# A change to a kernel

A Trainium2 kernel in raw Bass. Each change is traced through the code before it is run; then its result is given, and at the end why.

## The inputs

The reference program's inputs, by name, type and shape:

~~~text
x: float32 [8, 128, 256]
ctx_512: float32 [8, 128, 64]
L0_attn_Wq: float32 [256, 256]
L0_attn_bq: float32 [256]
L0_attn_Wk: float32 [256, 256]
L0_attn_bk: float32 [256]
L0_attn_Wv: float32 [256, 256]
L0_attn_bv: float32 [256]
L0_attn_Wo: float32 [256, 256]
L0_attn_bo: float32 [256]
L0_ffn_gate_w: float32 [8, 256]
L0_ffn_W: float32 [256, 256]
L0_ffn_atoms: float32 [64, 2048]
L0_ffn_expert_atom_weights: float32 [8, 64]
L0_ffn_importance: float32 [8, 2048]
L0_ffn_mask_idx: int32 [2048]
L1_attn_Wq: float32 [256, 256]
L1_attn_Wk: float32 [64, 256]
L1_attn_Wv: float32 [64, 256]
L1_attn_Wo: float32 [256, 256]
L1_xattn_Wq: float32 [256, 256]
L1_xattn_Wkv_expand: float32 [512, 64]
L1_xattn_Wout: float32 [256, 256]
L1_ffn_gate_w: float32 [256, 32]
L1_ffn_w_gate: float32 [32, 256, 176]
L1_ffn_w_up: float32 [32, 256, 176]
L1_ffn_w_down: float32 [32, 176, 256]
L1_ffn_sw_gate: float32 [256, 352]
L1_ffn_sw_up: float32 [256, 352]
L1_ffn_sw_down: float32 [352, 256]
~~~

## The kernel

This version passes the check below. Parts that the changes do not touch are left out, as marked.

~~~python
from contextlib import ExitStack
import numpy as np
import concourse.bass as bass
from concourse import mybir
F32 = mybir.dt.float32
F32R = mybir.dt.float32r
BF16 = mybir.dt.bfloat16
I32 = mybir.dt.int32
U32 = mybir.dt.uint32
ALU = mybir.AluOpType
ACT = mybir.ActivationFunctionType
AX = mybir.AxisListType
B, S, D = 8, 128, 256
KT = D // 128
CTX = 64
EPS = 1e-5
MASKED = -1e30
E0, ATOMS, NS = 8, 64, 2048
# ... lines 19 to 23 left out
LOW = 18
# ... lines 25 to 34 left out
        self.name, self.causal, self.scale = name, causal, scale
        self.wide = wide
        self.own_kv, self.project, self.rope, self.bias, self.out = own_kv, project, rope, bias, out
# ... lines 38 to 57 left out
def wait_apart(T, eng, sem, value):
    eng.wait_ge(sem, value)
    eng.sem_inc(T.passed, 1)
# ... lines 61 to 63 left out
    def sem(self, name):
        self.sems.append(self.nc.alloc_semaphore(f"{self.prefix}_{name}"))
        return self.sems[-1]
# ... lines 67 to 72 left out
def attention(nc, cfgs, T, F):
    V = B * len(cfgs)
    FFN_AT, FFN_HOSTS = 2 * B, B // 2
    STEPS = 11
    own = [cfgs[v // B] for v in range(V)]
    n = [cfg.pairs for cfg in own]
    before = [sum(n[:v]) for v in range(V + 1)]
    place = [v if v < FFN_AT else v + FFN_HOSTS for v in range(V)]
    at_place = {p: v for v, p in enumerate(place)}
    def unit(w):
        return at_place.get(w, -1)
    def has(v):
# ... lines 85 to 90 stand in the diff
        return sum(kind(own[u]) for u in range(v + 1))
    projected = lambda cfg: cfg.project
# ... lines 93 to 97 left out
    with Stage(nc, "at") as stage, ExitStack() as ctx:
        sem = stage.sem
# ... lines 100 to 123 left out
        att_ready = sem("att_ready")
# ... lines 125 to 128 left out
        res_done = sem("res_done")
        stat_done = sem("stat_done")
        aggr_done = sem("aggr_done")
        var_done = sem("var_done")
        rstd_done = sem("rstd_done")
        ln_done = sem("ln_done")
        placed = sem("placed")
        rope_a = sem("rope_a")
# ... lines 137 to 142 stand in the diff
        v = sem("v")
        eaw_done = sem("eaw_done")
        eaw_on_pe = sem("eaw_on_pe")
# ... lines 146 to 149 left out
        m_ready = sem("m_ready")
# ... lines 151 to 153 left out
        base_used = sem("base_used")
        pair_done = sem("pair_done")
        added = sem("added")
        f_step = sem("f_step")
        f_stat = sem("f_stat")
        f_normed = sem("f_normed")
        weight_exp = sem("weight_exp")
        f_var_done = sem("f_var_done")
        f_rstd_done = sem("f_rstd_done")
# ... lines 163 to 172 stand in the diff
            if c == hosted(w) - 1 and has(soon):
                return soon, 0
# ... lines 175 to 185 left out
            return (T.vaug_wide if own[v].wide else T.vaug)[v % 3]
        @block.sync
# ... lines 188 to 193 stand in the diff
            for j in range(KT):
                sp.dma_start(F.table[j * 128 * 256:(j + 1) * 128 * 256, :].rearrange("(p r) e -> p (r e)", p=128),
                             F.m_re[:, j, :]).then_inc(zeroed, 16)
            later = later_loads(T.arrays, T)
            for dst, src in later:
# ... lines 199 to 210 stand in the diff
                if not (has(m) and own[m].project):
                    return
                if m > 0:
                    pe.wait_ge(q_ready, m)
# ... lines 215 to 220 stand in the diff
                    pe.wait_ge(ln_done, m - B + 1)
                pe.sem_inc(T.passed, 1)
                for j in range(KT):
                    last = pe.transpose(PA[:, j * 128:(j + 1) * 128], T.x_all[:, m % B, j * 128:(j + 1) * 128], T.ident[:])
# ... lines 225 to 254 left out
            def project_v(m):
# ... lines 256 to 258 left out
                if m == 0:
                    pe.wait_ge(second_loaded, 16 * len(second))
# ... lines 261 to 282 left out
            def scores(v, c, u, r):
                j = 2 * (c % 2) + u
                rows = slice(32 * j, 32 * j + 32)
                first = r == 0 and not own[v].causal
# ... lines 287 to 351 left out
            def transpose_maxima(m):
# ... lines 353 to 356 left out
                pe.transpose(PB[:, 0:128], T.nm[:, :].bitcast(F32), T.ident[:]).then_inc(nmt_done, 1)
            def values(pair):
# ... lines 359 to 363 left out
                if c == 0:
                    pe.wait_ge(v_ready, v + 1)
                    if v > 0:
                        pe.wait_ge(att_ready, v)
                for r in range(2):
                    for x in range(4):
                        if cfg.wide:
                            u, kv, slot, first = x // 2, 8 * r + 4 * c + x, 2 * r + x % 2, c == 0 and r == 0
                            quarter, at = kv % 4, kv // 4
                        else:
                            u, kv, slot, first = r, 4 * (c % 2) + 2 * r + c // 2, x, c == 0 and r == 0
# ... lines 375 to 385 left out
            def transpose_att(m):
                if not (has(m) and own[m].out):
                    return
                pe.wait_ge(att_ready, m + 1)
# ... lines 390 to 396 stand in the diff
            def project_out(m):
                if not (has(m) and own[m].out):
                    return
                pe.wait_ge(at_copied, nth(m, with_out))
                for j in range(KT):
# ... lines 402 to 418 stand in the diff
                                     F.w3[:, t, :], start=(t == 0 and u == 0), stop=(t == ST - 1), skip_group_check=True)
                last.then_inc(eq_used, 1)
            def ffn_transpose(t):
# ... lines 422 to 424 left out
                if t > 0:
                    pe.wait_ge(base_used, t)
# ... lines 427 to 439 left out
            def ffn_pair(t, q):
                p = 4 * t + q
# ... lines 442 to 451 stand in the diff
                t = tile_of(w, c)
                if w == FFN_AT - 1 and c == 2:
                    ffn_transpose(0)
                elif w == FFN_AT - 1 and c == 3:
# ... lines 456 to 464 left out
            for w, c, count in hosts:
# ... lines 466 to 490 left out
                else:
                    values(previous(w, c))
# ... lines 493 to 502 stand in the diff
                if not (has(m) and own[m].project):
                    return
                act.wait_ge(xt_done, nth(m, projected))
                last = act.activation(T.xT[:, 0:256], PA[:, 0:256], ACT.Copy)
# ... lines 507 to 534 left out
            def exponentials(pair):
# ... lines 536 to 541 left out
                for u in range(2):
                    act.wait_ge(st_done, 2 * t + u + 1)
                    act.activation(T.pt[2 * (t % 2) + u][:, :], STB[u][:, :], ACT.Exp, scale=own[v].scale).then_inc(exp_done, 1)
            def copy_pv(m):
# ... lines 546 to 548 left out
                act.activation(T.pvs[:, :], PV[:, :], ACT.Copy).then_inc(pvs_copied, 1)
# ... lines 550 to 554 left out
            def copy_att(m):
# ... lines 556 to 558 left out
                act.activation(T.atT[:], M[:, 0:256], ACT.Copy).then_inc(at_copied, 1)
            def ffn_xt(t):
# ... lines 561 to 563 left out
                if t == 0:
                    act.wait_ge(m_ready, 2)
# ... lines 566 to 589 stand in the diff
                    copy_pv(unit(w - 1))
                    copy_v(unit(w + 2), (ATTN1, CROSS0, CROSS1))
                elif count == 2:
# ... lines 593 to 602 left out
                elif c == 2:
                    copy_att(unit(w - 1))
# ... lines 605 to 610 stand in the diff
                if not has(m) or own[m] is not ATTN1:
# ... lines 612 to 614 left out
                src = PA[:, 0:320].rearrange("p (h e) -> p h e", e=d)
# ... lines 616 to 619 left out
                dve.tensor_tensor(a, src, cos, ALU.mult).then_inc(rope_a, 1)
                for lo in (0, half):
                    sin = T.rope[:, 8 + lo:8 + lo + half].unsqueeze(1).broadcast_to([128, 40, half])
                    dve.tensor_tensor(r[:, :, lo:lo + half], src[:, :, half - lo:d - lo], sin, ALU.mult).then_inc(rope_a, 1)
                dve.wait_ge(rope_a, (m - FFN_AT + 1) * 3)
# ... lines 625 to 627 left out
                dve.tensor_tensor(out, T.rope_a[:, :].rearrange("p (g j z) -> p g j z", g=5, j=4),
                                  T.rope_b[:, :].rearrange("p (g j z) -> p g j z", g=5, j=4), ALU.add).then_inc(staged, 1)
            def queries(m):
# ... lines 631 to 633 left out
                dve.tensor_tensor(T.qT[m % 3][:, 0:256].rearrange("p (a q) -> p a q", a=2), PA[:, 0:256].rearrange("p (a q) -> p a q", a=2),
                                  T.b_q[:].unsqueeze(2).broadcast_to([128, 2, 128]), ALU.add).then_inc(q_ready, 1)
            def keys(m, wide):
                if not has(m) or own[m].wide != wide:
                    return
                if not wide:
                    dve.wait_ge(t2_done, nth(m, narrow))
                    dve.tensor_tensor(T.kk[m % 3][:, 0:256].rearrange("p (e k) -> p e k", e=2), PB[:, 0:128].unsqueeze(1).broadcast_to([128, 2, 128]),
                                      T.kinds[:, 2:4].unsqueeze(2).broadcast_to([128, 2, 128]), ALU.mult).then_inc(k_ready, 1)
# ... lines 643 to 651 left out
                else:
                    shape = [128, 2, 2, 128]
                    dve.tensor_tensor(out, k.unsqueeze(2).broadcast_to(shape), T.kinds[:, 0:2].unsqueeze(1).unsqueeze(3).broadcast_to(shape),
                                      ALU.mult).then_inc(k_ready, 1)
            def value_rows(m):
                if not has(m) or own[m] is not ATTN0:
# ... lines 658 to 663 stand in the diff
                if not pair:
# ... lines 665 to 671 left out
            def split_maxima(m):
# ... lines 673 to 681 left out
                dve.tensor_tensor(nm[:, :, heads:2 * heads], T.nmf[m % 2][:, :, 0:heads], nm[:, :, 0:heads].bitcast(F32), ALU.subtract).then_inc(nm_split, 1)
            def normalise(m):
# ... lines 684 to 699 left out
                if m > 0:
                    if own[m - 1].out:
                        dve.wait_ge(at_done, nth(m - 1, with_out))
                    else:
                        dve.wait_ge(res_done, m)
                dve.tensor_tensor(att, pv[..., 0:d], rec.unsqueeze(len(shape) - 1).broadcast_to(shape), ALU.mult).then_inc(att_ready, 1)
            def residual(m):
                if not has(m):
                    return
                x = T.x_all[:, m % B, :]
                if m > 0:
# ... lines 711 to 716 stand in the diff
                    dve.wait_ge(out_done, nth(m, with_out))
                    dve.tensor_tensor(T.res[:], M[:, 0:256], x, ALU.add).then_inc(res_done, 1)
                else:
                    dve.wait_ge(att_ready, m + 1)
                    dve.tensor_tensor(T.res[:], T.att[:], x, ALU.add).then_inc(res_done, 1)
                dve.wait_ge(res_done, m + 1)
                dve.bn_stats(T.stats[:], T.res[:]).then_inc(stat_done, 1)
                wait_apart(T, dve, stat_done, m + 1)
                dve.bn_aggr(T.mv[:], T.stats[:]).then_inc(aggr_done, 1)
                dve.wait_ge(aggr_done, m + 1)
                dve.tensor_scalar(T.vare[:], T.mv[:, 1:2], EPS, None, ALU.add).then_inc(var_done, 1)
            def norm(m):
# ... lines 729 to 731 left out
                dve.tensor_scalar(T.x_all[:, m % B, :], T.res[:], T.mv[:, 0:1], T.rstd[:], ALU.subtract, ALU.mult).then_inc(ln_done, 1)
            def choose(t):
                def after(k):
                    dve.wait_ge(f_step, t * STEPS + k)
                dve.wait_ge(base_done, t + 1)
                dve.tensor_scalar(F.logit[:], M[:, 256:264], -50.0, 50.0, ALU.max, ALU.min).then_inc(f_step, 1)
                wait_apart(T, dve, f_step, t * STEPS + 1)
                dve.max(F.top[:], F.logit[:]).then_inc(f_step, 1)
                after(2)
                dve.tensor_tensor(F.wdiff[:], F.top[:, 1:2], F.top[:, 0:1], ALU.subtract).then_inc(f_step, 1)
                dve.max_index(F.topi[:], F.top[:], F.logit[:]).then_inc(f_step, 1)
                after(4)
                dve.tensor_copy(F.topf[:], F.topi[:]).then_inc(f_step, 1)
                dve.wait_ge(weight_exp, t + 1)
                dve.tensor_scalar(F.p1[:], F.wexp[:], 1.0, None, ALU.add).then_inc(f_step, 1)
                after(6)
# ... lines 748 to 798 stand in the diff
                    ffn_norm(B - 1)
            def equal_places(t):
                if t == 0:
                    dve.wait_ge(columns_ready, 2)
                if t >= EQ:
                    dve.wait_ge(eq_used, t - EQ + 1)
                dve.tensor_scalar(F.eq[t % EQ][:], F.idx16, F.col_f[:, t:t + 1], None, ALU.is_equal).then_inc(eq_ready, 1)
            def atom_weights():
                dve.wait_ge(sparse_loaded, 16 * len(sparse))
# ... lines 808 to 819 stand in the diff
                dve.reciprocal(F.imp[:], F.imp[:]).then_inc(v, 1)
# ... lines 821 to 827 stand in the diff
                    dve.wait_ge(v, steps)
                    dve.tensor_copy(F.w3[:, :, part * 8:(part + 1) * 8], imp).then_inc(v, 1)
                    steps += 1
                    if part < 2:
                        dve.wait_ge(v, steps)
                        dve.tensor_tensor(imp, imp, F.w3[:, :, part * 8:(part + 1) * 8], ALU.subtract).then_inc(v, 1)
                        steps += 1
            def entry_sums():
                dve.tensor_scalar(F.pos_hi[:], F.idx_col[:], D - 1, 8, ALU.bitwise_and, ALU.logical_shift_left).then_inc(v, 1)
# ... lines 837 to 839 left out
                dve.wait_ge(eq_used, ST)
                c = M[:, 0:ST * 24].rearrange("p (t s e) -> p t s e", s=3, e=E0)
                dve.tensor_copy(F.sum8[:], c[:, :, 2, :]).then_inc(v, 1)
                for part, n in ((1, 16), (0, 17)):
                    dve.wait_ge(v, n)
                    dve.tensor_tensor(F.sum8[:], c[:, :, part, :], F.sum8[:], ALU.add).then_inc(v, 1)
# ... lines 846 to 848 left out
            dve.wait_ge(first_loaded, 16 * len(first))
            dve.tensor_copy(T.ident_bf[:], T.ident[:])
            dve.tensor_tensor(T.b_k[:], T.b_kk[:].unsqueeze(1).broadcast_to([128, 2, 2]), T.kinds[:, 0:2].unsqueeze(2).broadcast_to([128, 2, 2]), ALU.mult).then_inc(b_k_ready, 1)
            dve.tensor_copy(T.sel[:], T.rounds[:].unsqueeze(2).broadcast_to([128, 12, 128]))
            for i, m in enumerate((T.mask_qk, T.mask_kq)):
# ... lines 854 to 860 stand in the diff
                    split_maxima(unit(w + 1))
                if c == 0:
                    norm(unit(w - 2))
                    rope(unit(w + 2))
# ... lines 865 to 873 left out
                    value_rows(unit(w + 2))
# ... lines 875 to 887 stand in the diff
        @block.gpsimd
        def _(pool):
            def stage_qk(m):
                if not has(m) or own[m] is not CROSS0:
# ... lines 892 to 901 left out
            def rstd(m):
# ... lines 903 to 905 left out
                if m > 0:
# ... lines 907 to 919 stand in the diff
            for i in range(3):
                pool.memset(T.vaug_wide[i][:], 0.0).then_inc(v_cleared, 1)
                pool.memset(T.vaug[i][:], 0.0).then_inc(v_cleared, 1)
# ... lines 923 to 930 left out
            pool.memset(T.wd[64:128, UNITS - LOW:, :, :].rearrange("p u j n -> p (u j n)"), 0.0).then_inc(T.low_cleared, 1)
            pool.wait_ge(T.low_cleared, 1)
# ... lines 933 to 943 stand in the diff
                    pool.tensor_tensor(F.rstd[:], F.vare[:], T.half[:], ALU.pow).then_inc(f_rstd_done, 1)
# ... lines 945 to 956 left out
def flat(x_all, t):
    return x_all[:, bass.ds(t, 1), :].rearrange("p a c -> p (a c)")
def ktiles(w):
    return w.rearrange("(k p) n -> p k n", p=128)
# ... lines 961 to 972 stand in the diff
            (F.atoms[:], a["L0_ffn_atoms"]), (F.idx_row[:], broadcast(a["L0_ffn_mask_idx"]))]
def later_loads(a, T):
    return [(T.rope[:], a["rope"]), (T.a1_wqkv[:, :, 0:256], ktiles(a["L1_attn_Wq"])), (T.a1_wqkv[:, :, 256:320], ktiles(a["L1_attn_Wk"])),
            (T.a1_wqkv[:, :, 320:384], ktiles(a["L1_attn_Wv"])), (T.a1_wo[:], ktiles(a["L1_attn_Wo"])),
# ... lines 977 to 981 left out
def route(nc, a, T, G, banks):
    with Stage(nc, "r") as stage, ExitStack() as ctx:
        sem = stage.sem
# ... lines 985 to 994 left out
        placed = sem("placed")
# ... lines 996 to 1009 left out
        def _(pool):
            def add_share(t):
# ... lines 1012 to 1014 left out
                pool.tensor_tensor(T.x_all[:, t, :], T.x_all[:, t, :], G.share[t % 2][:], ALU.add).then_inc(shared, 1)
            pool.memset(T.wd[64:128, 0:UNITS - LOW, :, :].rearrange("p u j n -> p (u j n)"), 0.0).then_inc(T.high_cleared, 1)
# ... lines 1017 to 1128 left out
        def _(dve):
# ... lines 1130 to 1174 left out
            src = 0
            for shift in (1, 2, 4, 8, 16):
                then(dve.tensor_tensor(G.upto[1 - src][:, 16:48], G.upto[src][:, 16:48], G.upto[src][:, 16 - shift:48 - shift], ALU.add))
                src = 1 - src
# ... lines 1179 to 1220 left out
def load_units(a, T, units, eng, sem):
    lo, hi = max(units.start - 2, 0), units.stop - 2
    at, end = lo + 2, hi + 2
    count = 2 * KT + hi - lo
    for u in range(units.start, 2):
        m = slice(u * MI, (u + 1) * MI)
        eng.dma_start(T.wgu[:, u, :, 0:MI], ktiles(a["L1_ffn_sw_gate"][:, m])).then_inc(sem, 16)
        eng.dma_start(T.wgu[:, u, :, MI:2 * MI], ktiles(a["L1_ffn_sw_up"][:, m])).then_inc(sem, 16)
        eng.dma_start(T.wd[0:MH, UNITS - 1 - u, :, :], a["L1_ffn_sw_down"][m, :].rearrange("(j p) n -> p j n", p=MH)).then_inc(sem, 16)
        count += 3
    for j in range(KT):
        rows = slice(j * 128, (j + 1) * 128)
        eng.dma_start(T.wgu[:, at:end, j, 0:MI], a["L1_ffn_w_gate"][lo:hi, rows, :].rearrange("e p m -> p e m")).then_inc(sem, 16)
        eng.dma_start(T.wgu[:, at:end, j, MI:2 * MI], a["L1_ffn_w_up"][lo:hi, rows, :].rearrange("e p m -> p e m")).then_inc(sem, 16)
    for e in range(lo, hi):
        eng.dma_start(T.wd[0:MH, UNITS - 3 - e, :, :], a["L1_ffn_w_down"][e].rearrange("(j p) n -> p j n", p=MH)).then_inc(sem, 16)
    return 16 * count
def experts(nc, a, T, G, banks):
    with Stage(nc, "e") as stage, ExitStack() as ctx:
        sem = stage.sem
# ... lines 1241 to 1379 left out
def combine(nc, T, G, out):
    with Stage(nc, "c") as stage, ExitStack() as ctx:
        sem = stage.sem
# ... lines 1383 to 1399 left out
        def _(sp):
            for t in range(0, B, 2):
                sp.dma_start(G.y[:, t, :, :], entries[t]).then_inc(loaded[t], 16)
            for t in range(B):
                sp.wait_ge(res, sums + B + 1 + t + 1)
                sp.dma_start(out[t, :, :], T.x_all[:, t, :]).then_inc(stored, 16)
            sp.wait_ge(stored, 16 * B)
        @block.vector
        def _(dve):
            done = 0
            for pair in range(B // 2):
                for k in range(TOP):
                    for t in (2 * pair, 2 * pair + 1):
# ... lines 1413 to 1416 left out
                        dve.scalar_tensor_tensor(T.x_all[:, t, :], G.y[:, t, k, :], G.w[:, t, k:k + 1], T.x_all[:, t, :],
                                                 ALU.mult, ALU.add).then_inc(res, 1)
                        done += 1
            for t in range(B):
                dve.wait_ge(res, sums)
                dve.bn_stats(G.stats[:, t, :], T.x_all[:, t, :]).then_inc(stat, 1)
            for t in range(B):
                dve.wait_ge(stat, t + 1)
                dve.bn_aggr(G.mv[:, t, :], G.stats[:, t, :]).then_inc(res, 1)
            dve.wait_ge(res, sums + B)
            dve.tensor_scalar(G.vare[:], G.mv[:, :, 1], EPS, None, ALU.add).then_inc(res, 1)
            dve.wait_ge(rstd_done, 1)
            for t in range(B):
                dve.tensor_scalar(T.x_all[:, t, :], T.x_all[:, t, :], G.mv[:, t, 0:1], G.rstd[:, t:t + 1],
                                  ALU.subtract, ALU.mult).then_inc(res, 1)
def decoder(nc, a, out):
    with ExitStack() as ctx:
        T, F, G = Tensors(), Tensors(), Tensors()
        banks = [ctx.enter_context(nc.psum_tensor(f"bank{i}", [128, 512], F32)) for i in range(8)]
        T.SB, T.STB, T.PV, T.PA, T.PB, T.M = banks[0:2], banks[2:4], banks[4], banks[5], banks[6], banks[7]
# ... lines 1437 to 1439 left out
        keep = Memory(nc, start, end - weights)
        units = Memory(nc, end - weights, end)
        T.wgu = units("wgu", [128, UNITS, KT, 2 * MI])
# ... lines 1443 to 1449 stand in the diff
        T.row, T.columns_bf = keep("row", [128, 2]), keep("columns_bf", [128, 128], BF16)
        T.spare = keep("spare", [128, SLOTS])
        T.before_bf, T.ones_bf = keep("before_bf", [128, 128], BF16), keep("ones_bf", [128, 128], BF16)
        T.f1_gate = keep("f1_gate", [128, KT, E1])
        T.rstd, T.vare = keep("rstd", [128, 1]), keep("vare", [128, 1])
        T.stats, T.mv = keep("stats", [128, 6]), keep("mv", [128, 2])
        kept = keep.at
        BF, first = BF16, keep.at
        G.xT = keep("g_xT", [128, B, D])
# ... lines 1459 to 1464 left out
        keep.at = onehots_end = max(keep.at, onehots.at)
# ... lines 1466 to 1469 left out
        G.before, G.tied = keep("g_before", [128, B, GROUPS, GROUPS]), keep("g_tied", [128, B, GROUPS, GROUPS])
        G.top, G.topi, G.topf = keep("g_top", [128, B, 8]), keep("g_topi", [128, B, 8], U32), keep("g_topf", [128, B, 8])
# ... lines 1472 to 1482 left out
        G.stats, G.mv = keep("g_stats", [128, B, 6]), keep("g_mv", [128, B, 2])
        G.vare, G.rstd = keep("g_vare", [128, B]), keep("g_rstd", [128, B])
# ... lines 1485 to 1492 left out
        G.out_rows = nc.dram_tensor("out_rows", [(ENTRIES + SLOTS) * 128, D], F32).ap()
        shared_start = middle - (UNITS - LOW) * KT * 2 * MI * 4
        shared_end = middle + (UNITS - LOW) * 2 * D * 4
# ... lines 1496 to 1507 stand in the diff
        T.wo = {"a0": T.a0_wo, "a1": T.a1_wo, "x1": T.x1_wo}
        T.f0_wg = early("f0_wg", [128, KT, 264])
        T.nm, T.nmf = at("nm", [128, 128], F32R), [at(f"nmf{i}", [128, 4, 8]) for i in range(2)]
        T.qT, T.kk = ([at(f"{n}{i}", [128, 512]) for i in range(3)] for n in ("qT", "kk"))
        T.nm1 = at("nm1", [128, 128], F32R)
        T.qs = [at(f"qs{i}", [128, 5, 128]) for i in range(2)]
        T.pt = [at(f"pt{i}", [128, 512]) for i in range(4)]
        T.vaug_wide = [at(f"vaug_wide{i}", [128, 16 * COL]) for i in range(3)]
        T.vaug = [at(f"vaug{i}", [128, 2 * (4 * COL + COL // 2)]) for i in range(3)]
        T.pvs = at("pvs", [128, 512])
        T.xT = at("xT", [128, 384])
        T.att, T.atT, T.rec, T.res, T.xb = at("att", [128, D]), at("atT", [128, D]), at("rec", [128, 32]), at("res", [128, D]), at("xb", [128, D])
        ST = NS // 128
        F.table = nc.dram_tensor("sparse_table", [D * D, E0], F32).ap()
        F.m = at("f_m", [128, KT, E0, D])
        own = Memory(nc, at.at, shared_end)
# ... lines 1524 to 1533 stand in the diff
        F.eaw, F.eawmax, F.eawsum = ff("f_eaw", [E0, ATOMS]), ff("f_eawmax", [E0, 1]), ff("f_eawsum", [E0, 1])
        F.atoms, F.eawT, F.imp = ff("f_atoms", [ATOMS, NS]), ff("f_eawT", [ATOMS, E0]), ff("f_imp", [128, ST * E0])
        F.idx_row, F.idx_col = ff("f_idx_row", [128, NS], I32), ff("f_idx_col", [128, ST], I32)
        F.col_f, F.pos_hi, F.w3 = ff("f_col_f", [128, ST]), ff("f_pos_hi", [128, ST], I32), ff("f_w3", [128, ST, 3 * E0], BF16)
        F.idx16 = ff("f_idx16", [128, NS // 2], U32)[:].bitcast(mybir.dt.uint16)
        F.eq = [ff(f"f_eq{i}", [128, NS], BF16) for i in range(EQ)]
        F.pos, F.sum8 = early("f_pos", [128, ST], I32), early("f_sum8", [128, ST, E0])
        T.arrays = a
        T.passed, T.later_loaded, T.low_loaded, T.low_cleared, T.high_loaded, T.high_cleared = (
            ctx.enter_context(nc.semaphore(n)) for n in ("passed", "later_loaded", "low_loaded", "low_cleared", "high_loaded", "high_cleared"))
# ... lines 1544 to 1547 left out
def constants():
    q, k = np.arange(128)[:, None], np.arange(128)[None, :]
    masks = np.concatenate([np.where(k > q, MASKED, 0.0), np.where(q > k, MASKED, 0.0)], 1).astype(np.float32)
    row = np.arange(128)[:, None] % 32
    kinds = np.concatenate([row // 16 == np.arange(2), row // 8 == np.arange(2)], 1).astype(np.float32)
    wide, narrow = np.arange(4), np.arange(8)
    rounds = np.concatenate([(row < 8) & (row % 4 == wide), (row < 16) & (row % 8 == narrow)], 1).astype(np.float32)
# ... lines 1555 to 1557 left out
    rope = np.concatenate([cos, cos, -sin, sin], 1).astype(np.float32)
# ... lines 1559 to 1568 left out
def layout(inputs):
# ... lines 1570 to 1573 left out
    for name in ("L0_attn_bq", "L0_attn_bk"):
        a[name] = a[name].reshape(2, 128).T
    a["importance"] = a.pop("L0_ffn_importance").reshape(E0, NS // 128, 128).transpose(2, 1, 0).reshape(128, -1)
# ... lines 1577 to 1582 stand in the diff
    from concourse.bass_utils import run_bass_kernel_spmd
    nc = bacc.Bacc("TRN2", target_bir_lowering=False, num_devices=1)
    arrays = {f"in_{k}": v for k, v in layout(inputs).items()}
# ... lines 1586 to 1589 left out
~~~

## The check

Each version is built for the chip and then run in the instruction-level simulator with its race detector on. The run must end, and the outputs must be finite and agree with the reference within bounds. A version can fail by a data race, a semaphore race, a deadlock, NaN or inf, wrong values, a read of memory that it has not written, or a refusal by the build. The simulator fills memory that was never written with NaN and refuses most reads of bytes that still belong to an earlier tile.

## Change 1, to the kernel above

~~~diff
--- before.py
+++ after.py
@@ -85,6 +85,12 @@
         return 0 <= v < V
     def hosted(w):
         return max([n[unit(p)] for p in (w, w + 1) if p in at_place] or [n[0] if w < 0 else 4])
+    def expert_bank(t, q):
+        return T.STB[q % 2] if t == 0 else (T.PV, T.STB[0], T.STB[1])[(4 * (t - 1) + q) % 3]
+    def emptied(t, q):
+        if t == 0:
+            return 2 * (q - 1)
+        return 2 * (4 * t + q - 2)
     def tile_of(w, c):
         return 2 * (w - FFN_AT) + c // 2 if FFN_AT <= w < FFN_AT + FFN_HOSTS else None
     def nth(v, kind):
@@ -137,6 +143,7 @@
         table_back = sem("table_back")
         first_loaded = sem("first_loaded")
         second_loaded = sem("second_loaded")
+        third_loaded = sem("third_loaded")
         sparse_loaded = sem("sparse_loaded")
         cleared = sem("cleared")
         zeroed = sem("zeroed")
@@ -163,10 +170,12 @@
         block = ctx.enter_context(nc.Block())
         PA, PB, M, PV = T.PA, T.PB, T.M, T.PV
         ST = NS // 128
-        EARLY = {(-2, 1): range(0, 5), (-1, 0): range(5, 10), (-1, 1): range(10, 16)}
-        EARLY_PE = {(-1, 0): range(0, 5), (-1, 1): range(5, 10), (0, 0): range(10, 16)}
-        first, second, sparse = first_loads(T.arrays, T), second_loads(T.arrays, T), sparse_loads(T.arrays, F)
+        EQUAL_AT, PER = B + 1, 3
+        first, second, third = first_loads(T.arrays, T), second_loads(T.arrays, T), third_loads(T.arrays, T)
+        sparse = sparse_loads(T.arrays, F)
         sparse_done = 18
+        def cycle(w, c):
+            return 4 * (w - EQUAL_AT) + c
         SB, STB = T.SB, T.STB
         def s_pair(w, c):
             nxt, soon = unit(w + 1), unit(w + 2)
@@ -188,6 +197,8 @@
         def _(sp):
             for dst, src in first:
                 sp.dma_start(dst, src).then_inc(first_loaded, 16)
+            for dst, src in third:
+                sp.dma_start(dst, src).then_inc(third_loaded, 16)
             for dst, src in sparse:
                 sp.dma_start(dst, src).then_inc(sparse_loaded, 16)
             sp.wait_ge(cleared, 1)
@@ -199,12 +210,11 @@
                 sp.dma_start(dst, src).then_inc(T.later_loaded, 16)
             T.later_count = 16 * len(later)
             sp.wait_ge(T.low_cleared, 1)
-            sp.wait_ge(v, sparse_done)
-            T.low_count = load_units(T.arrays, T, range(LOW), sp, T.low_loaded)
-            sp.wait_ge(placed, NS // 128 * 16)
+            sp.wait_ge(placed, ST * 16)
             for j in range(KT):
                 sp.dma_start(F.m_re[:, j, :], F.table[j * 128 * 256:(j + 1) * 128 * 256, :]
                              .rearrange("(p r) e -> p (r e)", p=128)).then_inc(table_back, 16)
+            T.low_count = load_units(T.arrays, T, range(LOW), sp, T.low_loaded)
         @block.tensor
         def _(pe):
             def transpose_x(m):
@@ -215,6 +225,8 @@
                     pe.wait_ge(v_ready, m)
                 else:
                     pe.wait_ge(first_loaded, 16 * len(first))
+                if m == 1:
+                    pe.wait_ge(third_loaded, 16 * len(third))
                 if own[m] is ATTN1:
                     pe.wait_ge(f_normed, m - FFN_AT + 1)
                 elif m >= B:
@@ -390,7 +402,7 @@
                 if m > 0:
                     pe.wait_ge(res_done, m)
                 else:
-                    pe.wait_ge(v, sparse_done)
+                    pe.wait_ge(v, 7)
                 for j in range(KT):
                     last = pe.transpose(M[:, j * 128:(j + 1) * 128], T.att[:, j * 128:(j + 1) * 128], T.ident[:])
                 last.then_inc(at_done, 1)
@@ -402,17 +414,19 @@
                     last = pe.matmul(M[:, 0:256], T.atT[:, j * 128:(j + 1) * 128], T.wo[own[m].name][:, j, :],
                                      start=(j == 0), stop=(j == KT - 1))
                 last.then_inc(out_done, 1)
+            def transpose_atoms():
+                pe.wait_ge(v, 3)
+                pe.transpose(M[0:ATOMS, 384:384 + E0], F.eaw[:], T.ident[0:E0, 0:E0]).then_inc(eaw_on_pe, 1)
             def expert_atoms():
-                pe.wait_ge(v, 3)
-                pe.transpose(PV[0:ATOMS, 128:128 + E0], F.eaw[:], T.ident[0:E0, 0:E0]).then_inc(eaw_on_pe, 1)
                 pe.wait_ge(v, 4)
                 for t in range(ST):
-                    last = pe.matmul(PV[:, t * E0:(t + 1) * E0], F.atoms[:, t * 128:(t + 1) * 128], F.eawT[:],
+                    last = pe.matmul(M[:, 384 + t * E0:384 + (t + 1) * E0], F.atoms[:, t * 128:(t + 1) * 128], F.eawT[:],
                                      start=True, stop=True)
                 last.then_inc(eaw_on_pe, 1)
             def add_equal(t):
                 if t == 0:
                     pe.wait_ge(v, 12)
+                    pe.wait_ge(res_done, B)
                 pe.wait_ge(eq_ready, t + 1)
                 for u in range(ST):
                     last = pe.matmul(M[:, u * 24:(u + 1) * 24], F.eq[t % EQ][:, u * 128:(u + 1) * 128],
@@ -442,10 +456,12 @@
                 if p == 0:
                     pe.wait_ge(exp_done, 2 * before[FFN_AT])
                     pe.wait_ge(m_ready, 2)
-                if p >= 2:
-                    pe.wait_ge(added, 2 * (p - 1))
+                if p == 4:
+                    pe.wait_ge(att_ready, FFN_AT)
+                elif p >= 2:
+                    pe.wait_ge(added, emptied(t, q))
                 for j in range(KT):
-                    last = pe.matmul(STB[q % 2][:, :], F.xT[t % 2][:, j * 128:(j + 1) * 128], F.m[:, j, 2 * q:2 * q + 2, :],
+                    last = pe.matmul(expert_bank(t, q)[:, :], F.xT[t % 2][:, j * 128:(j + 1) * 128], F.m[:, j, 2 * q:2 * q + 2, :],
                                      start=(j == 0), stop=(j == KT - 1))
                 last.then_inc(pair_done, 1)
             def ffn(w, c):
@@ -493,10 +509,13 @@
                     transpose_maxima(unit(w + 1))
                     transpose_x(unit(w + 3))
                 ffn(w, c)
-                if (w, c) == (-2, 0):
+                if (w, c) == (-1, 1):
+                    transpose_atoms()
+                if (w, c) == (0, 1):
                     expert_atoms()
-                for t in EARLY_PE.get((w, c), ()):
-                    add_equal(t)
+                for t in range(PER * (cycle(w, c) - 1), PER * cycle(w, c)):
+                    if 0 <= t < ST:
+                        add_equal(t)
         @block.scalar
         def _(act):
             def copy_xt(m):
@@ -566,24 +585,25 @@
                 if t >= 2:
                     act.wait_ge(pair_done, 4 * t - 4)
                 act.activation(F.xT[t % 2][:], M[:, 0:256], ACT.Copy).then_inc(f_xt_copied, 1)
+            def ffn_weight(t):
+                if t == B:
+                    return
+                act.wait_ge(f_step, t * STEPS + 3)
+                act.activation(F.wexp[:], F.wdiff[:], ACT.Exp).then_inc(weight_exp, 1)
             def ffn(w, c):
                 t = tile_of(w, c)
                 if w == FFN_AT - 1 and c == 3:
                     ffn_xt(0)
-                elif t is not None and c % 2 == 0:
-                    act.wait_ge(f_step, t * STEPS + 3)
-                    act.activation(F.wexp[:], F.wdiff[:], ACT.Exp).then_inc(weight_exp, 1)
-                elif t is not None:
+                elif t == 0 and c == 0:
+                    ffn_weight(0)
+                elif t is not None and c % 2 == 1:
                     ffn_xt(t + 1)
+                    ffn_weight(t + 1)
             for dst, src in second:
                 act.dma_start(dst, src).then_inc(second_loaded, 16)
             for w, c, count in hosts:
                 exponentials(t_pair(w, c))
                 ffn(w, c)
-                if (w, c) == (-2, 0):
-                    act.wait_ge(v, 1)
-                    act.activation(F.eaw[:], F.eaw[:], ACT.Exp, bias=F.eawmax[:], accum_out=F.eawsum[:]).then_inc(eaw_done, 1)
-                    act.activation(F.imp[:], F.imp[:], ACT.Exp, scale=-1.0).then_inc(eaw_done, 1)
                 if count == 2 and c == 0:
                     copy_q(unit(w + 2), True)
                     copy_q(unit(w + 2), False)
@@ -605,6 +625,10 @@
                 else:
                     copy_maxima(unit(w + 1))
                     copy_xt(unit(w + 3))
+                if (w, c) == (-1, 0):
+                    act.wait_ge(v, 1)
+                    act.activation(F.eaw[:], F.eaw[:], ACT.Exp, bias=F.eawmax[:], accum_out=F.eawsum[:]).then_inc(eaw_done, 1)
+                    act.activation(F.imp[:], F.imp[:], ACT.Exp, scale=-1.0).then_inc(eaw_done, 1)
         @block.vector
         def _(dve):
             def rope(m):
@@ -658,6 +682,8 @@
                     return
                 if m < 3:
                     dve.wait_ge(v_ones, 6)
+                if m == 0:
+                    dve.wait_ge(second_loaded, 16 * len(second))
                 dve.wait_ge(vproj_done, m + 1)
                 dve.tensor_tensor(own[m].values(vaug(m))[..., 0:own[m].d], own[m].kv_heads(PA[:, 0:256]), own[m].kv_heads(T.b_v[:]), ALU.add).then_inc(v_ready, 1)
             def maxima(pair):
@@ -711,6 +737,8 @@
                     wait_apart(T, dve, ln_done, m)
                 if own[m].out:
                     if own[m].bias:
+                        if m == 0:
+                            dve.wait_ge(third_loaded, 16 * len(third))
                         dve.tensor_tensor(T.xb[:], x, T.b_o[:], ALU.add).then_inc(bias_done, 1)
                         dve.wait_ge(bias_done, nth(m, biased))
                         x = T.xb[:]
@@ -748,51 +776,57 @@
                 dve.reciprocal(F.p0[:], F.p1[:]).then_inc(f_step, 1)
                 after(7)
                 dve.tensor_tensor(F.p1[:], F.p0[:], F.wexp[:], ALU.mult).then_inc(f_step, 1)
-                dve.tensor_scalar(F.rw[:], T.iota[:, 0:E0], F.topf[:, 0:1], F.p0[:], ALU.is_equal, ALU.mult).then_inc(f_step, 1)
+                dve.tensor_scalar(F.rw[t % 2][:], T.iota[:, 0:E0], F.topf[:, 0:1], F.p0[:], ALU.is_equal, ALU.mult).then_inc(f_step, 1)
                 after(9)
                 dve.tensor_scalar(F.rw1[:], T.iota[:, 0:E0], F.topf[:, 1:2], F.p1[:], ALU.is_equal, ALU.mult).then_inc(f_step, 1)
                 after(10)
-                dve.tensor_tensor(F.rw[:], F.rw[:], F.rw1[:], ALU.add).then_inc(f_step, 1)
+                dve.tensor_tensor(F.rw[t % 2][:], F.rw[t % 2][:], F.rw1[:], ALU.add).then_inc(f_step, 1)
             def ffn_start(t):
-                dve.tensor_tensor(F.acc[:, 0, :], M[:, 0:256], T.x_all[:, t, :], ALU.add).then_inc(base_used, 1)
-                dve.wait_ge(base_used, t + 1)
-                dve.wait_ge(f_step, t * STEPS + STEPS)
+                dve.tensor_tensor(F.acc[t % 2][:, 0, :], M[:, 0:256], T.x_all[:, t, :], ALU.add).then_inc(base_used, 1)
             def ffn_add(t, e):
                 if e % 2 == 0:
                     dve.wait_ge(pair_done, t * 4 + (e // 2 + 1))
                 if e:
                     dve.wait_ge(added, t * E0 + e)
-                dve.scalar_tensor_tensor(F.acc[:, (e + 1) % 2, :], STB[e // 2 % 2][:, (e % 2) * 256:(e % 2 + 1) * 256],
-                                         F.rw[:, e:e + 1], F.acc[:, e % 2, :], ALU.mult, ALU.add).then_inc(added, 1)
+                else:
+                    dve.wait_ge(base_used, t + 1)
+                    dve.wait_ge(f_step, t * STEPS + STEPS)
+                dve.scalar_tensor_tensor(F.acc[t % 2][:, (e + 1) % 2, :], expert_bank(t, e // 2)[:, (e % 2) * 256:(e % 2 + 1) * 256],
+                                         F.rw[t % 2][:, e:e + 1], F.acc[t % 2][:, e % 2, :], ALU.mult, ALU.add).then_inc(added, 1)
             def ffn_stats(t):
                 dve.wait_ge(added, t * E0 + E0)
-                dve.bn_stats(F.stats[:], F.acc[:, 0, :]).then_inc(f_stat, 1)
+                dve.bn_stats(F.stats[:], F.acc[t % 2][:, 0, :]).then_inc(f_stat, 1)
                 wait_apart(T, dve, f_stat, t * 2 + 1)
                 dve.bn_aggr(F.mv[:], F.stats[:]).then_inc(f_stat, 1)
                 dve.wait_ge(f_stat, t * 2 + 2)
                 dve.tensor_scalar(F.vare[:], F.mv[:, 1:2], EPS, None, ALU.add).then_inc(f_var_done, 1)
             def ffn_norm(t):
                 dve.wait_ge(f_rstd_done, t + 1)
-                dve.tensor_scalar(T.x_all[:, t, :], F.acc[:, 0, :], F.mv[:, 0:1], F.rstd[:], ALU.subtract, ALU.mult).then_inc(f_normed, 1)
+                dve.tensor_scalar(T.x_all[:, t, :], F.acc[t % 2][:, 0, :], F.mv[:, 0:1], F.rstd[:], ALU.subtract, ALU.mult).then_inc(f_normed, 1)
                 dve.wait_ge(f_normed, t + 1)
             def ffn(w, c):
                 t = tile_of(w, c)
-                if w == FFN_AT - 1 and c in (1, 2):
+                if w == FFN_AT - 1 and c == 3:
                     dve.wait_ge(table_back, 16 * KT)
-                    j = c - 1
-                    dve.tensor_copy(F.m[:, j, :, :], F.m_re[:, j, :].rearrange("p (r e) -> p e r", e=E0)).then_inc(m_ready, 1)
+                    for j in range(KT):
+                        dve.tensor_copy(F.m[:, j, :, :], F.m_re[:, j, :].rearrange("p (r e) -> p e r", e=E0)).then_inc(m_ready, 1)
                 elif t is not None and c % 2 == 0:
                     if t == 0:
                         dve.wait_ge(m_ready, 2)
                         dve.wait_ge(T.later_loaded, T.later_count)
-                    choose(t)
-                    if t > 0:
+                        choose(0)
+                        ffn_start(0)
+                    else:
                         ffn_norm(t - 1)
-                    ffn_start(t)
                     for e in range(E0 // 2):
                         ffn_add(t, e)
                 elif t is not None:
-                    for e in range(E0 // 2, E0):
+                    for e in range(E0 // 2, E0 - 2):
+                        ffn_add(t, e)
+                    if t + 1 < B:
+                        choose(t + 1)
+                        ffn_start(t + 1)
+                    for e in range(E0 - 2, E0):
                         ffn_add(t, e)
                     ffn_stats(t)
                 elif w == FFN_AT + FFN_HOSTS and c == 0:
@@ -808,12 +842,14 @@
                 dve.tensor_reduce(F.eawmax[:], F.eaw[:], AX.X, ALU.max, negate=True).then_inc(v, 1)
                 dve.tensor_copy(F.col_f[:], F.idx_col[:]).then_inc(columns_ready, 1)
                 dve.tensor_copy(F.idx16, F.idx_row[:]).then_inc(columns_ready, 1)
+            def normal_weights():
                 dve.wait_ge(eaw_done, 1)
                 dve.reciprocal(F.eawsum[:], F.eawsum[:]).then_inc(v, 1)
                 dve.wait_ge(v, 2)
                 dve.tensor_scalar(F.eaw[:], F.eaw[:], F.eawsum[:], None, ALU.mult).then_inc(v, 1)
+            def atom_columns():
                 dve.wait_ge(eaw_on_pe, 1)
-                dve.tensor_copy(F.eawT[:], PV[0:ATOMS, 128:128 + E0]).then_inc(v, 1)
+                dve.tensor_copy(F.eawT[:], M[0:ATOMS, 384:384 + E0]).then_inc(v, 1)
                 dve.wait_ge(eaw_done, 2)
                 dve.tensor_scalar(F.imp[:], F.imp[:], 1.0, None, ALU.add).then_inc(v, 1)
                 dve.wait_ge(v, 5)
@@ -821,7 +857,7 @@
             def entry_values():
                 dve.wait_ge(v, 6)
                 dve.wait_ge(eaw_on_pe, 2)
-                dve.tensor_tensor(F.imp[:], PV[:, 0:ST * E0], F.imp[:], ALU.mult).then_inc(v, 1)
+                dve.tensor_tensor(F.imp[:], M[:, 384:384 + ST * E0], F.imp[:], ALU.mult).then_inc(v, 1)
                 imp = F.imp[:].rearrange("p (t e) -> p t e", e=E0)
                 steps = 7
                 for part in range(3):
@@ -854,7 +890,6 @@
                 dve.tensor_copy(m[:].rearrange("p (h k) -> p h k", h=4),
                                 T.masks[:, i * 128:(i + 1) * 128].unsqueeze(1).broadcast_to([128, 4, 128]))
             dve.wait_ge(b_k_ready, 1)
-            dve.wait_ge(second_loaded, 16 * len(second))
             for w, c, count in hosts:
                 maxima(s_pair(w, c))
                 if c == count - 2:
@@ -875,13 +910,18 @@
                 if c == count - 1:
                     residual(unit(w - 1))
                 ffn(w, c)
-                if (w, c) == (-2, 0):
+                if (w, c) == (-1, 0):
                     atom_weights()
-                if (w, c) == (-2, 1):
+                if (w, c) == (-1, 1):
+                    normal_weights()
+                if (w, c) == (0, 0):
+                    atom_columns()
+                if (w, c) == (1, 0):
                     entry_values()
-                for t in EARLY.get((w, c), ()):
-                    equal_places(t)
-                if (w, c) == (0, 1):
+                for t in range(PER * cycle(w, c), PER * cycle(w, c) + PER):
+                    if 0 <= t < ST:
+                        equal_places(t)
+                if cycle(w, c) == 7:
                     entry_sums()
             dve.tensor_copy(T.before_bf[:], T.before[:])
             dve.tensor_copy(T.columns_bf[:], T.columns[:])
@@ -907,13 +947,13 @@
                     pool.wait_ge(ln_done, m)
                 pool.tensor_tensor(T.rstd[:], T.vare[:], T.half[:], ALU.pow).then_inc(rstd_done, 1)
             def place_entries(t):
-                if not 0 <= t < NS // 128:
-                    return
-                if t > 0:
-                    wait_apart(T, pool, placed, t * 16)
-                else:
+                if not 0 <= t < ST:
+                    return
+                if t == 0:
                     pool.wait_ge(v, sparse_done)
                     pool.wait_ge(zeroed, 16 * KT)
+                else:
+                    wait_apart(T, pool, placed, t * 16)
                 pool.indirect_dma_start(F.table[:, :], bass.IndirectOffsetOnAxis(ap=F.pos[:, t:t + 1], axis=0),
                                         F.sum8[:, t, :], None).then_inc(placed, 16)
             pool.memset(F.m_re[:], 0.0).then_inc(cleared, 1)
@@ -933,11 +973,9 @@
             for w, c, count in hosts:
                 if c == 0:
                     stage_qk(unit(w + 3))
-                    place_entries(2 * w - 2)
-                if c == 1:
-                    place_entries(2 * w - 1)
                 if c == count - 1:
                     rstd(unit(w - 1))
+                place_entries(cycle(w, c) - 8)
                 t = tile_of(w, c)
                 if t is not None and c % 2 == 1:
                     pool.wait_ge(f_var_done, t + 1)
@@ -961,12 +999,12 @@
 def broadcast(v):
     return v.rearrange("(a n) -> a n", a=1).broadcast_to([128, v.shape[0]])
 def first_loads(a, T):
-    return [(T.ident[:], a["ident"]), (T.x_all[:], a["x"].rearrange("b p c -> p b c")),
-            (T.a0_wqk[:, :, 0:256], ktiles(a["L0_attn_Wq"])), (T.a0_wqk[:, :, 256:512], ktiles(a["L0_attn_Wk"])),
-            (T.b_q[:], a["L0_attn_bq"]), (T.b_kk[:], a["L0_attn_bk"]), (T.kinds[:], a["kinds"]), (T.masks[:], a["masks"]),
-            (T.rounds[:], a["rounds"])]
+    return [(T.packed[:], a["packed"]), (T.x_all[:, 0, :], a["x"][0]),
+            (T.a0_wqk[:, :, 0:256], ktiles(a["L0_attn_Wq"])), (T.a0_wqk[:, :, 256:512], ktiles(a["L0_attn_Wk"]))]
 def second_loads(a, T):
-    return [(T.a0_wv[:], ktiles(a["L0_attn_Wv"])), (T.b_v[:], broadcast(a["L0_attn_bv"])), (T.a0_wo[:], ktiles(a["L0_attn_Wo"])),
+    return [(T.a0_wv[:], ktiles(a["L0_attn_Wv"])), (T.b_v[:], broadcast(a["L0_attn_bv"]))]
+def third_loads(a, T):
+    return [(T.x_all[:, 1:B, :], a["x"][1:B].rearrange("b p c -> p b c")), (T.a0_wo[:], ktiles(a["L0_attn_Wo"])),
             (T.b_o[:], broadcast(a["L0_attn_bo"])), (T.c_all[:], a["ctx_512"].rearrange("b p c -> p b c"))]
 def sparse_loads(a, F):
     return [(F.idx_col[:], a["mask_idx_columns"]), (F.eaw[:], a["L0_ffn_expert_atom_weights"]), (F.imp[:], a["importance"]),
@@ -1443,7 +1481,8 @@
         middle = units.at
         T.wd = units("wd", [128, UNITS, 2, D])
         T.x_all = keep("x_all", [128, B, D])
-        T.ident = keep("ident", [128, 128])
+        T.packed = keep("packed", [128, 404])
+        T.ident = T.packed[:, 0:128]
         T.half = keep("half", [128, 1])
         T.iota = keep("iota", [128, E1])
         T.lower = keep("lower", [128, GROUPS * GROUPS])
@@ -1496,12 +1535,13 @@
         early = Memory(nc, kept, end - weights)
         at = Memory(nc, shared_start, shared_end)
         T.before, T.columns = early("before", [128, 128]), early("columns", [128, 128])
-        T.masks, T.kinds, T.rope = early("masks", [128, 256]), early("kinds", [128, 4]), early("rope", [128, 16])
-        T.rounds, T.sel = early("rounds", [128, 12]), early("sel", [128, 12, 128], F32R)
+        T.masks, T.kinds, T.rope = T.packed[:, 128:384], T.packed[:, 384:388], early("rope", [128, 16])
+        T.rounds, T.sel = T.packed[:, 388:400], early("sel", [128, 12, 128], F32R)
         T.c_all = early("c_all", [128, B, CTX])
         T.ident_bf = early("ident_bf", [128, 128], BF16)
         T.mask_qk, T.mask_kq = early("mask_qk", [128, 512], BF16), early("mask_kq", [128, 512], BF16)
-        T.b_q, T.b_kk, T.b_k, T.b_v, T.b_o = early("b_q", [128, 2]), early("b_kk", [128, 2]), early("b_k", [128, 2, 2]), early("b_v", [128, 256]), early("b_o", [128, 256])
+        T.b_q, T.b_kk = T.packed[:, 400:402], T.packed[:, 402:404]
+        T.b_k, T.b_v, T.b_o = early("b_k", [128, 2, 2]), early("b_v", [128, 256]), early("b_o", [128, 256])
         T.a0_wqk, T.a0_wv, T.a0_wo = early("a0_wqk", [128, KT, 512]), early("a0_wv", [128, KT, 256]), early("a0_wo", [128, KT, 256])
         T.a1_wqkv, T.a1_wo = early("a1_wqkv", [128, KT, 384]), early("a1_wo", [128, KT, 256])
         T.x1_wq, T.x1_wkv, T.x1_wo = early("x1_wq", [128, KT, 256]), early("x1_wkv", [CTX, 512]), early("x1_wo", [128, KT, 256])
@@ -1524,10 +1564,10 @@
         F.m_re = at("f_m_re", [128, KT, D * E0])
         T.rope_a, T.rope_b = own("rope_a", [128, 320]), own("rope_b", [128, 320])
         F.xT = [own(f"f_xT{i}", [128, D]) for i in range(2)]
-        F.acc = own("f_acc", [128, 2, D])
+        F.acc = [own(f"f_acc{i}", [128, 2, D]) for i in range(2)]
         F.logit, F.top, F.topi, F.topf = own("f_logit", [128, 8]), own("f_top", [128, 8]), own("f_topi", [128, 8], U32), own("f_topf", [128, 8])
         F.wdiff, F.wexp, F.p0, F.p1 = (own(n, [128, 1]) for n in ("f_wdiff", "f_wexp", "f_p0", "f_p1"))
-        F.rw, F.rw1 = own("f_rw", [128, 8]), own("f_rw1", [128, 8])
+        F.rw, F.rw1 = [own(f"f_rw{i}", [128, 8]) for i in range(2)], own("f_rw1", [128, 8])
         F.rstd, F.vare = own("f_rstd", [128, 1]), own("f_vare", [128, 1])
         F.stats, F.mv = own("f_stats", [128, 6]), own("f_mv", [128, 2])
         ff = Memory(nc, end - weights, shared_start)
@@ -1577,6 +1617,7 @@
     a["mask_idx_columns"] = a["L0_ffn_mask_idx"].reshape(NS // 128, 128).T
     a = {k: np.ascontiguousarray(v) for k, v in a.items()}
     a.update(constants())
+    a["packed"] = np.concatenate([a.pop("ident"), a.pop("masks"), a.pop("kinds"), a.pop("rounds"), a.pop("L0_attn_bq"), a.pop("L0_attn_bk")], 1)
     return a
 def kernel(**inputs):
     import concourse.bacc as bacc
~~~

### Trace

1. Hunks in order.
 - `expert_bank` and `emptied`: tile 0 keeps `STB[q % 2]`; later tiles rotate PV, STB0, STB1.
 - `third_loaded` is added. EARLY/EARLY_PE become `cycle(w, c) = 4*(w-9)+c` with PER = 3.
 - SP: third loads are added, the `v` wait is removed, and `load_units` moves behind `table_back`.
 - PE: waits on `third_loaded` and on `v` 7. Atom products move from PV to M columns 384:512. `add_equal` waits `res_done` 8.
 - ACT: `ffn_weight` moves to odd cycles for tiles 1 to 7; the `Exp` work moves to (-1,0).
 - DVE: `acc` and `rw` get two copies, `choose(t+1)` runs inside tile t, `m` copies run at (15,3), and sparse steps are rescheduled.
 - Pool: `place_entries(cycle - 8)`.
 - Loads and memory: `packed` [128,404] holds ident, masks, kinds, rounds, b_q and b_kk.

2. Does `packed` line up? Widths 128+256+4+12+2+2 = 404; slices 0:128, 128:384, 384:388, 388:400, 400:402, 402:404 match the concatenation order. `layout` reshapes both biases to 128 rows before packing. `first_loaded` still covers these operands. With each tensor rounded up to 32 bytes, keep grows by 1632 - 512 = 1120 bytes and early loses 1024+32+64+32+32 = 1184. The later stages' room in keep cannot be totalled from the printed lines.

3. Third loads: x_all[1:8], a0_wo, b_o, c_all. PE waits `third_loaded` at `transpose_x(1)`, w = -2. Its reads of a0_wo at w = 1 and of later x rows follow on the same queue. DVE waits in `residual(0)` before reading b_o, and row 0 is in the first loads. The removed DVE wait on `second_loaded` protected b_v; `value_rows(0)` now takes it. PE's read of a0_wv still has its own wait.

4. `v` counts: eawmax 1 at (-1,0); eawsum 2 and eaw 3 at (-1,1); eawT 4, imp 5 and 6 at (0,0); product 7 through 12 at (1,0); `entry_sums` ends at 18. ACT at (-1,0) waits 1, transpose at (-1,1) waits 3, `expert_atoms` at (0,1) waits 4, `add_equal(0)` waits 12. Each wait asks for an increment placed at or before that point of the walk. No cycle appears here.

5. M in the early phase. The transpose writes M[0:64,384:392]; DVE reads it after `eaw_on_pe` 1; the matmuls overwrite only after `v` 4. DVE reads columns 384:512 after `eaw_on_pe` 2. The next PE write to bank M is `transpose_att(0)` at w = 1, which waits `v` 7, and increment 7 is the very instruction that reads M. By the Trainium skill's PSUM page two engines may not touch one bank and quadrant at once; this wait separates them. Could that wait deadlock? Increment 7 comes in DVE's cycle (1,0). The exact PE slot of `transpose_att` for count 2 is left out; `residual(0)`, which needs its result, is at (1,1), consistent with a later slot.

6. Does `add_equal` lose its sums? It opens M[:,0:384] at cycle 1 = (9,1) and ends with t = 15 at cycle 6 = (10,2). The PSUM page says a later `first_mm` in that bank clears its bits. `T.wo` names only a0, a1 and x1, and `residual` has a path without a projection, so CROSS0 units 8 to 15 do not write M. Unit 7's M use ends with `residual(7)` at w = 8, and `pe.wait_ge(res_done, B)` demands it. The next writer is `ffn_transpose(0)` at (15,2).

7. That writer must follow `entry_sums`, which reads M at cycle 7 = (10,3). Its own wait lines are left out. PE before (15,2) has consumed DVE work for units placed after (10,3), such as their `k_ready`, and the VectorE queue is strict FIFO. The order therefore holds transitively.

8. The `eq` ring: DVE makes t = 3k..3k+2 at cycle k, and PE consumes them at k+1. At k = 5, t = 15 closes it. EQ is left out; with the smaller batches of 3 instead of 5 or 6 the ring is less strained than before.

9. Placement: cycle 8 = (11,0) gives t = 0, cycle 23 = (14,3) gives t = 15. `v` reaches 18 at cycle 7. SP waits `placed` 256, reads the table back, then loads units over the sparse buffers. The removed `v` 18 wait is implied, since Pool waited on it before its first scatter; `eq_used` 16 and `eaw_on_pe` 2 precede that in DVE.

10. `m_ready` now comes at (15,3), while ACT's `ffn_xt(0)` waits for it in (15,3). DVE reaches it after `residual(14)`, whose inputs are from earlier cycles. `own` starts at the address where `F.m_re` starts, so xT and acc overlay it; ACT and DVE wait `m_ready` 2 before touching them, and PE reads xT only behind ACT's copy. The two extra copies cost 2080 bytes.

11. Expert banks by hand, p = 4t+q. p = 2 waits 2 and p = 3 waits 4, freeing STB0 and STB1. p = 4 takes PV after `att_ready` 16, which follows the copy out of PV. p = 5 takes STB0, last used by p = 2: needs 6, `emptied` gives 2*3 = 6. p = 6 takes STB1, last p = 3: needs 8, gets 8. p = 7 reuses PV of p = 4: needs 10, gets 10. p = 31 takes PV, last p = 28: needs 58, gets 58. All exact.

12. After p = 31, attention's `values(16)` writes PV without its own wait on `added`. Could it beat DVE's last add? Transposed scores of unit 16 write STB first, and STB was likewise read by the last adds of the passing code, so an ordering on `added` must lie in the omitted score lines. If it asks for all 64, PV is covered; the line itself is not visible.

13. Tile overlap. During tile t, DVE does adds 4 and 5, `choose(t+1)`, `ffn_start(t+1)`, then adds 6 and 7. `acc[(t+1)%2]` was last read by `ffn_norm(t-1)`, already run. `rw` alternates too. The f_step increments still total 11 per tile. `wexp` is rewritten after f_step 11(t+1)+3, past the read at 11t+8. `mv` and `stats` stay behind `ffn_norm(t-1)`.

14. Does `choose(t+1)` deadlock? It needs `base_done` t+2. PE needs `base_used` t+1 for the transpose, set one tile earlier, and ACT does `ffn_xt(t+1)` before `ffn_weight(t+1)`. Pair (t,3) needs only 8t+2 adds, so PE is not held by adds 6 and 7. ACT is now held longer in odd cycles ahead of its own copies. A cycle would need PE, ahead of its odd `ffn`, to need one of those copies. `copy_maxima` and `copy_xt` at c = 3 serve next-cycle work, and `split_maxima` runs at c = 2. The c = 1 copies are left out.

15. Forecast: every traced count meets its buffer. The riskiest new access is pair p = 4 and its successors in PV, closed by `pe.wait_ge(att_ready, FFN_AT)` and `emptied`. Residual risks are a deadlock around ACT's odd-cycle wait and an unordered PV reuse after the last tile. A pass is expected.

Verdict before the run: it passes the check (chance of passing: 69 in 100).

### Result

The version passed the check. It also gave the right result on a Trainium2 chip.

## Why change 1 passed

A near version failed with a data race:

~~~text
RaceCondition: Single-core race (core 0)
WRITE(sparse_table) without proper synchronization with prior op WRITE(sparse_table) that updates at_placed2 to 16, but this WRITE only waited on at_placed2 >= 0. Both are SDMA packets (numbered per (queue, engine) ring, over the whole run, in the order their producers registered them): prior is packet #2 on SWDGE queue 0 (qPoolDynamic) engine 15; current is packet #4 on SWDGE queue 0 (qPoolDynamic) engine 0: different SDMA engines of one queue, and nothing but a waited semaphore orders packets across engines. Remedy: wait the earlier DMA's semaphore before issuing the later one, or keep every [cut]
[cut]
~~~

From that version to this one (the hunks that bear on the fault; 8 others are left out):

~~~diff
--- before.py
+++ after.py
@@ -139,5 +139,5 @@
         rstd_done = sem("rstd_done")
         ln_done = sem("ln_done")
-        placed = [sem(f"placed{i}") for i in range(4)]
+        placed = sem("placed")
         rope_a = sem("rope_a")
         table_back = sem("table_back")
@@ -211,6 +211,5 @@
             T.later_count = 16 * len(later)
             sp.wait_ge(T.low_cleared, 1)
-            for t in range(4):
-                sp.wait_ge(placed[t], ST // 4 * 16)
+            sp.wait_ge(placed, ST * 16)
             for j in range(KT):
                 sp.dma_start(F.m_re[:, j, :], F.table[j * 128 * 256:(j + 1) * 128 * 256, :]
@@ -952,8 +953,8 @@
                     pool.wait_ge(v, sparse_done)
                     pool.wait_ge(zeroed, 16 * KT)
-                if t >= 4:
-                    wait_apart(T, pool, placed[t % 4], t // 4 * 16)
+                else:
+                    wait_apart(T, pool, placed, t * 16)
                 pool.indirect_dma_start(F.table[:, :], bass.IndirectOffsetOnAxis(ap=F.pos[:, t:t + 1], axis=0),
-                                        F.sum8[:, t, :], None).then_inc(placed[t % 4], 16)
+                                        F.sum8[:, t, :], None).then_inc(placed, 16)
             pool.memset(F.m_re[:], 0.0).then_inc(cleared, 1)
             for i in range(3):
@@ -973,8 +974,7 @@
                 if c == 0:
                     stage_qk(unit(w + 3))
-                for t in range(3 * (cycle(w, c) - ST // 2 - 2), 3 * (cycle(w, c) - ST // 2 - 1)):
-                    place_entries(t)
                 if c == count - 1:
                     rstd(unit(w - 1))
+                place_entries(cycle(w, c) - 8)
                 t = tile_of(w, c)
                 if t is not None and c % 2 == 1:
~~~

The easiest place to break was the run of sixteen scatters into `F.table`. Each `place_entries(t)` writes rows chosen by `F.pos`, and nothing printed keeps two scatters off the same rows. `wait_apart(T, pool, placed, t * 16)` keeps it right: scatter t is issued only once all t earlier ones have posted their full 16. One scatter is then in flight at a time, so one semaphore `placed` also counts unambiguously. SP reads the table back after `ST * 16` = 256.

The near version used four semaphores, waited only from `t >= 4`, and then only on `placed[t % 4]`, the scatter four back. Scatter 2 raises `at_placed2` to 16, and scatters 3, 4 and 5 wait for no value of it; t = 6 is the first that does. The message reports that pair: a write that "only waited on at_placed2 >= 0". It does not name the later t; it is 3, 4 or 5, likely 4.

The message states the deciding rule: only a waited semaphore orders packets across engines. The Trainium skill's DMA page agrees that nothing orders DMAs across the 16 engines. The passing kernel before the change had the same chain; the change only swaps its branches. Whether the near version gives wrong values on a chip is not run; `add_equal` suggests repeated rows may carry equal sums.

The trace in hindsight. No step decided the scatter order: step 9 counts the `placed` total of 256 and the cycles correctly, but never asks whether two scatters may overlap, the risk the near version shows.

Step 14 is false in "Pair (t,3) needs only 8t+2 adds": at t = 0 `emptied(0, 3)` is 2 * (3 - 1) = 4, not 2. Four adds are done by the even cycle, so its conclusion stands.

Step 12's "without its own wait on `added`" rests on left-out lines of `values`, as does its ordering through the score lines. Step 14 also leaves the c = 1 copies unseen, and step 2 the room in keep. The build and pass settle those doubts for the simulator, and the chip gave the right result too.

To carry over. When a change reschedules or re-counts indirect DMA scatters into one DRAM table, check for each scatter that its wait covers every earlier scatter that may hit the same rows, not just the one sharing its semaphore.
